# A change to a kernel

A Trainium2 kernel in Tile. Each change is traced through the code before it is run; then its result is given, and at the end why.

## The inputs

From the reference program:

~~~python
kernel_name = 'mk_gnn_preln_d1_gnn_r8_bad59f'
def setup_inputs(seed: int=0):
    np.random.seed(seed)
    _w = jnp.asarray
    def _rec_inputs():
        import jax
        import jax.numpy as jnp
        _gk = jax.random.key(seed)
        x = -0.0003713 + 1 * jax.random.normal(jax.random.fold_in(_gk, 1), (12500, 256), jnp.float32)
        src = jax.random.randint(jax.random.fold_in(_gk, 2), (200000,), 0, 12500, jnp.int32)
        dst = jnp.minimum((12500 * jax.random.uniform(jax.random.fold_in(_gk, 3), (200000,)) ** 2.0).astype(jnp.int32), 99999)
        _o = jnp.argsort(dst, stable=True)
        src = src[_o]
        dst = dst[_o]
        return (x, src, dst)
    x, src, dst = _rec_inputs()
    def _L0_gnn_setup():
        import jax, jax.numpy as jnp
        import numpy as np
        N, HID, HEADS = (6250, 256, 8)
        D = HID // HEADS
        E = 100000
        def _gnn_layer(x, edge_index, Wq, bq, Wk, bk, Wv, bv, Wskip, bskip, gamma, beta):
            n = x.shape[0]
            src, dst = (edge_index[0], edge_index[1])
            q = (x @ Wq + bq).reshape(n, HEADS, D)
            k = (x @ Wk + bk).reshape(n, HEADS, D)
            v = (x @ Wv + bv).reshape(n, HEADS, D)
            logits = jnp.einsum('ehd,ehd->eh', q[dst], k[src]) / jnp.sqrt(jnp.float32(D))
            seg_max = jax.ops.segment_max(logits, dst, num_segments=n)
            expv = jnp.exp(logits - seg_max[dst])
            denom = jax.ops.segment_sum(expv, dst, num_segments=n)
            attn = expv / denom[dst]
            agg = jax.ops.segment_sum(attn[:, :, None] * v[src], dst, num_segments=n)
            out = agg.reshape(n, HID) + (x @ Wskip + bskip)
            h = jax.nn.gelu(out, approximate=False)
            y = x + h
            mu = jnp.mean(y, axis=-1, keepdims=True)
            var = jnp.var(y, axis=-1, keepdims=True)
            return (y - mu) / jnp.sqrt(var + 1e-05) * gamma + beta
        key = jax.random.key(seed)
        ks = jax.random.split(key, 12)
        s = 0.02
        x = jax.random.normal(ks[0], (N, HID), dtype=jnp.float32)
        edge_index = jax.random.randint(ks[1], (2, E), 0, N, dtype=jnp.int64)
        Wq = jax.random.normal(ks[2], (HID, HID), dtype=jnp.float32) * s
        bq = jnp.zeros((HID,), dtype=jnp.float32)
        Wk = jax.random.normal(ks[3], (HID, HID), dtype=jnp.float32) * s
        bk = jnp.zeros((HID,), dtype=jnp.float32)
        Wv = jax.random.normal(ks[4], (HID, HID), dtype=jnp.float32) * s
        bv = jnp.zeros((HID,), dtype=jnp.float32)
        Wskip = jax.random.normal(ks[5], (HID, HID), dtype=jnp.float32) * s
        bskip = jnp.zeros((HID,), dtype=jnp.float32)
        gamma = jnp.ones((HID,), dtype=jnp.float32)
        beta = jnp.zeros((HID,), dtype=jnp.float32)
        return {'x': x, 'edge_index': edge_index, 'Wq': Wq, 'bq': bq, 'Wk': Wk, 'bk': bk, 'Wv': Wv, 'bv': bv, 'Wskip': Wskip, 'bskip': bskip, 'gamma': gamma, 'beta': beta}
    _L0_gnn_all = _L0_gnn_setup()
    _L0_gnn_in = {k: v for k, v in _L0_gnn_all.items() if k in ('Wq', 'bq', 'Wk', 'bk', 'Wv', 'bv', 'Wskip', 'bskip', 'gamma', 'beta')}
    del _L0_gnn_all
    return {'x': x, 'src': src, 'dst': dst, 'L0_gnn_Wq': _L0_gnn_in['Wq'], 'L0_gnn_bq': _L0_gnn_in['bq'], 'L0_gnn_Wk': _L0_gnn_in['Wk'], 'L0_gnn_bk': _L0_gnn_in['bk'], 'L0_gnn_Wv': _L0_gnn_in['Wv'], 'L0_gnn_bv': _L0_gnn_in['bv'], 'L0_gnn_Wskip': _L0_gnn_in['Wskip'], 'L0_gnn_bskip': _L0_gnn_in['bskip'], 'L0_gnn_gamma': _L0_gnn_in['gamma'], 'L0_gnn_beta': _L0_gnn_in['beta']}
~~~

## The kernel

This version passes the check below. Parts that the changes do not touch are left out, as marked.

~~~python
import math
from contextlib import ExitStack
import concourse.bass as bass
import concourse.tile as tile
from concourse import mybir
from concourse._compat import with_exitstack
from concourse.bass import ds
from concourse.masks import make_identity
F32 = mybir.dt.float32
BF16 = mybir.dt.bfloat16
I32 = mybir.dt.int32
AF = mybir.ActivationFunctionType
# ... lines 13 to 17 left out
P = 128
HEADS = 8
# ... lines 20 to 22 left out
S = 8
K = 3
CH = K * P
# ... lines 26 to 39 left out
def gnn_kernel(ctx: ExitStack, tc: tile.TileContext, x, src, dst, Wq, bq, Wk, bk, Wv, bv,
               Wskip, bskip, gamma, beta, out):
    nc = tc.nc
    N, HID = x.shape
    E = src.shape[0]
    D = HID // HEADS
    KC = HID // P
    SUMS = HEADS * (D + 1)
    KV = 2 * HID
    NBLK = N // P + 1
    NP = NBLK * P
    NB = next(n for n in (7, 6, 5, 4, 3, 2, 1) if NBLK % n == 0)
# ... lines 52 to 70 left out
    def weights(t, w):
        return nc.sync.dma_start(t, w.rearrange("(c p) n -> p c n", p=P))
# ... lines 73 to 75 left out
    def pieces(b3, b, scale, places=range(2)):
        with tc.tile_pool(name="pcs", bufs=1) as pool:
# ... lines 78 to 98 left out
    def transposed(pool, psum, h):
        ps = psum.tile([P, KC, P], F32, name="ps_t")
        for c in range(KC):
            nc.tensor.transpose(ps[:, c, :], h[:, c * P:(c + 1) * P], ident)
        hT = pool.tile([P, KC, P], F32, name="hT")
# ... lines 104 to 114 left out
    def project(between):
# ... lines 116 to 123 left out
        with tc.tile_pool(name="proj_c", bufs=1) as cpool, \
                tc.tile_pool(name="proj", bufs=2) as pool, \
                tc.tile_pool(name="proj_ps", bufs=2, space=PSUM) as psum:
            def load(b0, n):
                xt = pool.tile([P, 6, HID], F32, name="x_in", bufs=3)[:, :n, :]
# ... lines 129 to 146 left out
            def prepare(g):
# ... lines 148 to 151 left out
                xt = x_in[g]
# ... lines 153 to 174 left out
            for g, (b0, n) in enumerate(zip(starts, sizes)):
# ... lines 176 to 197 left out
                for b in range(n):
                    hT, turned = transposed(pool, psum, h[:, b, :])
# ... lines 200 to 211 left out
    def queries(q_tab):
        with tc.tile_pool(name="qry", bufs=2) as pool, \
                tc.tile_pool(name="qry_ps", bufs=2, space=PSUM) as psum:
            for b in range(NBLK):
                h = pool.tile([P, HID], F32, name="h_q")
                nc.sync.dma_start(h, h_tab[b * P:(b + 1) * P, :])
                hT, _ = transposed(pool, psum, h)
# ... lines 219 to 226 left out
    def finish(pool, psum, n, xt, sums, weights, h, b_s, bet, o):
# ... lines 228 to 233 left out
        for b in range(n):
            hT, _ = transposed(pool, psum, h[:, b, :])
# ... lines 236 to 253 left out
    NST = -(-(LEN + LEN // 128) // (CH - 1))
# ... lines 255 to 271 left out
    with tc.tile_pool(name="pln", bufs=1) as pool, tc.tile_pool(name="pln_e", bufs=1) as ep, \
            tc.tile_pool(name="pln_ps", bufs=1, space=PSUM) as psum:
        at = []
# ... lines 275 to 286 left out
    with branch.Else():
# ... lines 288 to 291 left out
        with tc.tile_pool(name="gfin", bufs=2) as pool, \
                tc.tile_pool(name="gfin_c", bufs=1) as cpool, \
                tc.tile_pool(name="gfin_ps", bufs=2, space=PSUM) as psum:
# ... lines 295 to 298 left out
            for b0 in range(0, NBLK, NB):
                xt = pool.tile([P, NB, HID], F32, name="x_f")
                sums = pool.tile([P, NB, SUMS], F32, name="sums")
# ... lines 302 to 311 left out
                for t, tab, w in ((sums, gtab, SUMS), (h, h_tab, HID)):
                    nc.sync.dma_start(t, tab[b0 * P:(b0 + NB) * P, :w]
                                      .rearrange("(b p) d -> p b d", p=P))
                s4 = sums.rearrange("p b (h d) -> p b h d", h=HEADS)
                finish(pool, psum, NB, xt, s4[:, :, :, :D], s4[:, :, :, D], h, b_s, bet, o)
# ... lines 317 to 344 left out
def early_rows(tc, pool, psum, src, n, NST, ident, late):
# ... lines 346 to 348 left out
    nc.sync.dma_start(rows_i, bass.AP(tensor=src.tensor,
                                      offset=src.offset + EARLY * STEP + (K - 1) * P - 1,
# ... lines 351 to 353 left out
    ps = psum.tile([P, K, NST], F32, name="ps_i")
    late(nc.tensor.transpose(ps[:, 0, :n], rows_f, ident[:n, :n]))
    at = pool.tile([P, n], I32, name="rows_at")
    nc.vector.tensor_copy(at, ps[:, 0, :n])
    return at
def gather_early(nc, pool, x, at, x_early):
    n, _, HID = x_early.shape
# ... lines 361 to 371 left out
def make_plan(tc, pool, ep, psum, src, dst, N, LEN, NST, SLACK, NT, dram, ident, flag, idx, d0_row,
              slot_row, e_tab, pen_tab, products, early):
# ... lines 374 to 397 left out
    gathers = early()
# ... lines 399 to 421 left out
    step = pool.tile([NST, 1], F32, name="step")
    nc.gpsimd.iota(step, pattern=[[0, 1]], base=0, channel_multiplier=STEP,
                   allow_small_or_imprecise_dtypes=True)
    at = pool.tile([NST, S], F32, name="at_f")
# ... lines 426 to 441 left out
    for s in range(S):
        ps = psum.tile([P, K, NST], F32, name="ps_i")
        for j in range(K):
# ... lines 445 to 458 left out
    turn = pool.tile([NST, S], F32, name="turn")
    nc.vector.tensor_tensor(turn, df[:, :, CH - 1], last, op=OP.min)
    nc.vector.tensor_sub(turn, turn, d0)
# ... lines 462 to 466 left out
    line = pool.tile([1, 2, S], F32, name="line")
# ... lines 468 to 498 left out
    nc.vector.tensor_scalar(full, done, float(P), None, op0=OP.is_ge)
# ... lines 500 to 550 left out
    ps = psum.tile([1, 3, P], F32, name="ps_w")
# ... lines 552 to 566 left out
    slot = pool.tile([NST, CH], F32, name="slot_n")
    nc.gpsimd.iota(slot, pattern=[[1, CH]], base=0, channel_multiplier=0,
                   allow_small_or_imprecise_dtypes=True)
# ... lines 570 to 586 left out
    pen = pool.tile([NST, S, CH + 1], F32, name="pen", tag="sch")
    nc.vector.memset(pen[:, :, 0:1], -BIG)
    nc.vector.memset(pen[:, :, CH:], -BIG)
    nc.vector.tensor_tensor(pen[:, :, 1:CH], dl[:, :, 1:], dl[:, :, :CH - 1], op=OP.is_equal)
    nc.vector.tensor_scalar(pen[:, :, 1:CH], pen[:, :, 1:CH], BIG, -BIG, op0=OP.mult,
                            op1=OP.add)
    for i in range(2):
        nc.gpsimd.dma_start(pen_tab[:, i], pen)
# ... lines 595 to 602 left out
    row(5, lambda t: nc.vector.tensor_tensor(t, dl, turn[:, :, None].to_broadcast([NST, S, CH]),
# ... lines 604 to 613 left out
    ps = psum.tile([2, P], F32, name="ps_w")
# ... lines 615 to 628 left out
def make_near(tc, near, near_n, late):
    nc = tc.nc
    wide = S * WN
    with tc.tile_pool(name="near", bufs=1) as pool:
# ... lines 633 to 687 left out
def walk_streams(tc, N, HID, NST, KL, many, ident, idx, d0_row, slot_row, near, near_n, e_tab, pen_tab, h_tab,
# ... lines 689 to 691 left out
    KV = kv_tab.shape[1]
    SUMS = HID + HEADS
    D = HID // HEADS
    SH = S * HEADS
    KC = HID // P
# ... lines 697 to 700 left out
    def keep(ins):
        before = latest.get(ins.ins.engine)
        if before is not None:
            tc.add_manual_dep(ins.ins, before, mybir.DependencyInfo(
                mybir.DependencyClass.NoSync, mybir.DependencyReason.DATA), reason="kept order")
        latest[ins.ins.engine] = ins.ins.name
        return ins
    def loaded(a, most):
        return nc.values_load_multi_w_load_instructions(
            a, engines=[SP], min_val=0, max_val=most,
            skip_runtime_bounds_check_because=IN_RANGE)[1]
    class Pair:
        own, depth = "", 2
        def __init__(self, pool, m, ps_h, ps_o, keep):
            self.pool, self.m, self.ps_h, self.ps_o, self.keep = pool, m, ps_h, ps_o, keep
        def places(self):
# ... lines 717 to 726 stand in the diff
            rows = loaded(slot_row[0:1, self.m, 2:4], S * NT - P)
            for b, (node, row) in enumerate(zip(nodes, rows)):
                self.keep(nc.sync.dma_start(self.sums[:, b, :], tab[ds(row, P), :]))
                self.keep(nc.sync.dma_start(self.x[:, b, :], x[ds(node, P), :]))
                self.keep(nc.sync.dma_start(self.h[:, b, :], h_tab[ds(node, P), :]))
        def divisors(self):
            self.den = self.pool.tile([P, 2, HEADS], F32, name="den")
            self.keep(nc.vector.tensor_scalar(self.den, self.sums[:, :, :HEADS], 1e-30, None,
                                              op0=OP.max))
            self.keep(nc.vector.reciprocal(self.den, self.den))
        def turn(self):
            ps = self.ps_h()
            for b in range(2):
# ... lines 740 to 748 stand in the diff
                self.den[:, :, :, None].to_broadcast([P, 2, HEADS, D])))
        def skip(self):
            self.ps = self.ps_o()
            self.keep(nc.tensor.matmul(self.ps, one_row, b_s3, start=True, stop=False,
                                       skip_group_check=True))
            for b in range(2):
                for c in range(KC):
                    self.keep(nc.tensor.matmul(self.ps[:, b, :], self.hT[:, b, c, :], w_s[:, c, :],
                                               start=False, stop=False, skip_group_check=True))
# ... lines 758 to 763 left out
        def stats(self):
            self.keep(nc.vector.tensor_add(self.g, self.g, self.h))
            st = self.pool.tile([P, 2, 6], F32, name="st")
            self.mv = self.pool.tile([P, 2, 2], F32, name="mv" + self.own, bufs=self.depth)
            for b in range(2):
                self.keep(nc.vector.bn_stats(st[:, b, :], self.g[:, b, :]))
            for b in range(2):
                self.keep(nc.vector.bn_aggr(self.mv[:, b, :], st[:, b, :]))
        def root(self):
            self.rstd = self.pool.tile([P, 2], F32, name="rstd" + self.own, bufs=self.depth)
            self.keep(nc.scalar.activation(self.rstd, self.mv[:, :, 1], AF.Sqrt, bias=eps))
# ... lines 775 to 795 left out
        def store(self, b):
            if b == 0 and not self.own:
                self.nodes = loaded(slot_row[0:1, self.m, 0:2], N - P)
            self.keep(nc.sync.dma_start(out[ds(self.nodes[b], P), :], self.y[:, b, :]))
    class Last(Pair):
        own, depth = "_l", 4
        def __init__(self, pool, m, room, ps_h, ps_o, keep):
            Pair.__init__(self, pool, m, ps_h, ps_o, keep)
            self.room = room
        def places(self):
            room = self.room
            self.sums = room[:, :2 * SUMS].rearrange("p (b d) -> p b d", b=2)
# ... lines 808 to 815 stand in the diff
            for b, node in enumerate(self.nodes):
                self.keep(nc.sync.dma_start(self.x[:, b, :], x[ds(node, P), :]))
                self.keep(nc.sync.dma_start(self.h[:, b, :], h_tab[ds(node, P), :]))
        def find_sums(self):
            self.rows = loaded(slot_row[0:1, self.m, 2:4], S * NT - P)
        def fetch_sums(self):
            for b, row in enumerate(self.rows):
                self.keep(nc.sync.dma_start(self.sums[:, b, :], tab[ds(row, P), :]))
    rest = []
    with ExitStack() as es:
        def pool_of(name, bufs, **kw):
            return es.enter_context(tc.tile_pool(name=name, bufs=bufs, **kw))
        one = pool_of("wk1", 1)
        gath = pool_of("gath", 6)
        early = pool_of("early", 3)
        hold = pool_of("hold", 2)
        hot = pool_of("hot", 2)
        work = pool_of("work", 2)
        fin = pool_of("fin", 2)
        qe_ps = pool_of("qe_ps", 2, space=PSUM)
        hot_ps = pool_of("hot_ps", 2, space=PSUM)
        xt_ps = pool_of("xt_ps", 1, space=PSUM)
        ag_ps = pool_of("ag_ps", 1, space=PSUM)
        ones = one.tile([P, 1], F32, name="ones")
        nc.vector.memset(ones, 1.0)
        low0 = one.tile([SH, 1], F32, name="low0")
# ... lines 842 to 851 left out
        def table_of(function):
            keep(nc.scalar.activation(dummy[:, 1:2], dummy[:, 0:1], function))
        def tiles_of(c):
            return KL if c == NST - 1 else K
        step = [dict() for _ in range(NST + 3)]
        def where(s):
            return (0, NARROW[s], WNN) if s in NARROW else (s // 2 - 1, s % 2 * WN, WN)
        def prefetch(c):
            g = step[c]
            g["et"] = early.tile([6 * S, CH], BF16, name="et")
# ... lines 862 to 873 stand in the diff
        def turn_windows(c, part):
            g = step[c]
            tiles = (range(1), range(1, 3))[part]
            ps = hot_ps.tile([P, 2, KC, P], F32, name="ps_hot")[:, :len(tiles)]
            for b, i in enumerate(tiles):
                for k in range(KC):
                    keep(nc.tensor.transpose(ps[:, b, k, :], g["hw"][:, i, k * P:(k + 1) * P],
                                             ident))
            g["hwT"] = hold.tile([P, 2, KC, P], F32, name="hwT", bufs=1)[:, :len(tiles)]
            keep(nc.scalar.copy(g["hwT"], ps))
        def queries(c, part):
            g = step[c]
            if part == 0:
                g["qw"] = hold.tile([P, 3, HID], F32, name="qw")
# ... lines 888 to 892 left out
            for b in range(n):
                for k in range(KC):
                    keep(nc.tensor.matmul(ps[:, b, :], g["hwT"][:, b, k, :], w_q[:, k, :],
                                          start=False, stop=k == KC - 1, skip_group_check=True))
            keep(nc.scalar.copy(g["qw"][:, tiles, :], ps))
        def gather(c, j):
            t = gath.tile([P, S, KV], F32, name="kv")
            for s in range(1 if is_early(c) and j == K - 1 else 0, S):
# ... lines 901 to 903 left out
            step[c].setdefault("kv", []).append(t)
        def gather_next(c, j):
            if c + 2 < NST and j < tiles_of(c + 2):
                gather(c + 2, j)
        def is_early(c):
            return EARLY <= c < NST - 1
        def early_fetch(c):
            if is_early(c):
                step[c]["xe"] = hold.tile([P, HID], F32, name="xe")
                keep(nc.sync.dma_start(step[c]["xe"], x_early[c - EARLY]))
        def early_stats(c):
            g = step[c]
            st = hold.tile([P, 6], F32, name="st_e")
            g["mv"] = hold.tile([P, 2], F32, name="mv_e")
            g["rs"] = hold.tile([P, 2], F32, name="rs_e")
            keep(nc.vector.bn_stats(st, g["xe"]))
            keep(nc.vector.bn_aggr(g["mv"], st))
        def early_root(c):
            g = step[c]
            keep(nc.scalar.activation(g["rs"][:, 0:1], g["mv"][:, 1:2], AF.Sqrt, bias=eps))
        def early_normal(c):
            g = step[c]
            keep(nc.vector.reciprocal(g["rs"][:, 0:1], g["rs"][:, 0:1]))
            keep(nc.vector.scalar_tensor_tensor(g["rs"][:, 1:2], g["mv"][:, 0:1], -1.0,
                                                g["rs"][:, 0:1], op0=OP.mult, op1=OP.mult))
            keep(nc.scalar.activation(g["xe"], g["xe"], AF.Relu, scale=g["rs"][:, 0:1],
                                      bias=g["rs"][:, 1:2]))
        def early_turn(c):
            g = step[c]
            ps = hot_ps.tile([P, 2, KC, P], F32, name="ps_hot")[:, 0]
            for k in range(KC):
                keep(nc.tensor.transpose(ps[:, k, :], g["xe"][:, k * P:(k + 1) * P], ident))
            g["xT"] = hold.tile([P, KC, P], F32, name="xT_e", bufs=1)
            keep(nc.scalar.copy(g["xT"], ps))
        def early_project(c):
            g = step[c]
            ps = hot_ps.tile([P, 2 * HID], F32, name="ps_hot")
            keep(nc.tensor.matmul(ps, one_row, b_kv3.rearrange("o b d -> o (b d)"), start=True,
                                  stop=False, skip_group_check=True))
            for k in range(KC):
                keep(nc.tensor.matmul(ps, g["xT"][:, k, :], w_kv[:, k, :], start=False,
                                      stop=k == KC - 1, skip_group_check=True))
            keep(nc.scalar.copy(g["kv"][K - 1][:, 0, :], ps))
# ... lines 947 to 954 left out
        def hot_n(c, j):
            n = near_n.shape[1]
            if j == 0:
                step[c]["to_n"] = hot.tile([P, K, n], F32, name="to_n", bufs=1)
            ps = hot_ps.tile([P, S * WN], F32, name="ps_hot")[:, :n]
            keep(nc.tensor.matmul(ps, step[c]["et"][:, j * P:(j + 1) * P], near_n, start=True,
                                  stop=True))
            keep(nc.scalar.activation(step[c]["to_n"][:, j, :], ps, AF.Relu, scale=-1.0,
                                      bias=ones))
        def spread(c, j, half):
            g = step[c]
            ps = qe_ps.tile([P, 2, 2, HID], F32, name="ps_qe")
            for a in range(2):
                for b in range(2):
                    r = slice(b * WN, (b + 1) * WN)
                    keep(nc.tensor.matmul(ps[:, b, a, :],
                                          g["to_e"][r, 2 * half + a, j * P:(j + 1) * P],
                                          g["qw"][r, (half + a) * half, :], start=True, stop=True))
            g["qe", half] = ps
        def times(c, j, half):
            g = step[c]
            k = g["kv"][j][:, 4 * half:4 * half + 4, :HID].rearrange("p (a b) d -> p a b d", a=2)
            keep(nc.vector.tensor_tensor(k, g["qe", half].rearrange("p b a d -> p a b d"), k,
                                         op=OP.mult))
        def total(c, j):
            g = step[c]
            if j == 0:
                g["L"] = work.tile([P, K, SH], F32, name="L")
            keep(nc.vector.tensor_reduce(g["L"][:, j, :].rearrange("p (s h) -> p s h", s=S),
                                         g["kv"][j][:, :, :HID].rearrange(
                                             "p s (h d) -> p s h d", h=HEADS),
                                         AX.X, OP.add))
        def turn(c, j):
            g = step[c]
            if j == 0:
                g["xt"] = xt_ps.tile([P, 512], F32, name="ps_x")
            keep(nc.tensor.transpose(g["xt"][:SH, j * P:(j + 1) * P], g["L"][:, j, :], ident))
            if j == 0:
                keep(nc.scalar.copy(g["xt"][:SH, 0:1],
                                    low0 if c == 0 else step[c - 1]["M"][:, CH - 1:]))
        def maxima(c):
            g = step[c]
            n = tiles_of(c) * P
            X, R, pen = g["xt"][:SH, :n], g["xt"][SH:, :n], g["pen"]
            M = g["M"] = work.tile([SH, CH], F32, name="M")[:, :n]
            W = g["W"] = work.tile([SH, CH], F32, name="W", bufs=1)[:, :n]
            keep(nc.vector.tensor_tensor_scan(R, pen[:SH, :n], X, -BIG, op0=OP.add, op1=OP.max))
            keep(nc.vector.tensor_tensor_scan(mirrored(M, 0, n), mirrored(pen[SH:, :], 1, n),
                                              mirrored(R, 0, n), -BIG, op0=OP.add, op1=OP.max))
            keep(nc.vector.tensor_tensor(W, X, M, op=OP.subtract))
# ... lines 1005 to 1018 stand in the diff
                                    g["w"][:, j, :].rearrange("p (s h) -> p s h", s=S)))
        def weigh(c, j):
            g = step[c]
            t = g["vw"][j]
            wj = g["w"][:, j, :].rearrange("p (s h) -> p s h", s=S)
            keep(nc.vector.tensor_tensor(
                t[:, :, HEADS:].rearrange("p s (h d) -> p s h d", h=HEADS),
                wj[:, :, :, None].to_broadcast([P, S, HEADS, D]),
                g["kv"][j][:, :, HID:].rearrange("p s (h d) -> p s h d", h=HEADS), op=OP.mult))
            if j == 0:
                keep(nc.vector.tensor_tensor(t[:, :, :HEADS], wj, wden[c % 2], op=OP.mult))
        def add_up(c, i, tiles=range(K)):
            g = step[c]
            streams = [s for s in range(S) if where(s)[0] == i]
            if tiles[0] == 0:
                g["ps", i] = (hot_ps.tile([P, 2 * HID], F32, name="ps_hot")
                              if i == 1 or i == 2 and c > NST - 3 else
                              ag_ps.tile([P, 2 * HID], F32, name="ps_a"))[:, :SUMS]
            ps = g["ps", i]
            for j in tiles:
                for s in streams:
                    _, at, w = where(s)
                    keep(nc.tensor.matmul(ps[at:at + w, :],
                                          g["to_n"][:, j, i * P + at:i * P + at + w],
                                          g["vw"][j][:, s, :], start=j == 0,
                                          stop=j == tiles_of(c) - 1, skip_group_check=True))
            if tiles[-1] < tiles_of(c) - 1:
                return
            if i == 0:
                g["sums"] = work.tile([P, 3, SUMS], F32, name="sums_w", bufs=1)
                g["nodes"] = nodes(c)
            keep(nc.scalar.copy(g["sums"][:, i, :], ps))
            if c + 1 < NST:
                for s in streams:
                    at = where(s)[1]
                    keep(nc.scalar.copy(step[c + 1]["kv"][0][0:1, s, HID - HEADS:],
                                        ps[at:at + 1, :]))
            for s in streams:
                _, at, w = where(s)
                keep(nc.sync.dma_start(table[s, ds(g["nodes"][s], USED[w]), :],
                                       g["sums"][at + 1:at + 1 + USED[w], i, :]))
        due = {}
        for m in range(NPAIR):
            due.setdefault(min(NST, FIN_FIRST + m * FIN_RATE // 32), []).append(m)
        assert all(len(ms) == 1 for c, ms in due.items() if c < NST)
        rest = due.get(NST - 1, []) + due.get(NST, [])
        extra = [m for m in rest if m >= SURE]
        rest = [m for m in rest if m < SURE]
        prefetch(0)
# ... lines 1068 to 1089 stand in the diff
            hot_e(1, i)
        for j in range(K - 1):
            for half in range(2):
                times(0, j, half)
                spread(0, j + 1, half)
            total(0, j)
            if j == 0:
                nc.vector.memset(step[0]["kv"][0][0:1, :, HID - HEADS:], 0.0)
            turn(0, j)
        assert len(rest) <= 4
        lasts, banks = [], {}
        def room(i):
            if i % 2 == 0:
                room.tile = gath.tile([P, S, KV], F32, name="kv").rearrange("p s d -> p (s d)")
            half = S * KV // 2
            return room.tile[:, i % 2 * half:i % 2 * half + half]
# ... lines 1106 to 1111 left out
        def last(i):
            if i < len(rest):
                lasts.append(Last(fin, rest[i], room(i),
                                  lambda: hot_ps.tile([P, 2, KC, P], F32, name="ps_hot"),
                                  bank(i), keep))
                lasts[i].fetch_rows()
        pair = before = None
        for c in range(NST - 1):
            pair_next = None
            if c in due:
                pair_next = Pair(fin, due[c][0],
                                 lambda: hot_ps.tile([P, 2, KC, P], F32, name="ps_hot"),
# ... lines 1124 to 1146 stand in the diff
                pair.turn()
                pair.divisors()
# ... lines 1149 to 1172 stand in the diff
            if pair:
                pair.add()
            if c + 2 < NST:
# ... lines 1176 to 1227 stand in the diff
        c = NST - 1
        for j in range(tiles_of(c)):
            if tiles_of(c) == K and j < 2:
                times(c, K - 1, j)
            hot_n(c, j)
            if tiles_of(c) == K and j == 1:
                total(c, K - 1)
        if tiles_of(c) == K:
            turn(c, K - 1)
        maxima(c)
        if pair:
            table_of(AF.Gelu)
            pair.divisors()
            pair.divide()
        if before:
            before.factors()
        turn_back(c)
        weights(c)
        weigh(c, 0)
        if pair:
            pair.add()
            pair.gelu()
        if before:
            before.normal()
            before.shifted()
        for p in lasts[:1]:
            p.turn()
        for j in range(1, tiles_of(c) - 1):
            weigh(c, j)
        for i in range(3):
            add_up(c, i, range(tiles_of(c) - 1))
        weigh(c, tiles_of(c) - 1)
        for p in lasts:
            p.find_sums()
        for i in range(3):
            add_up(c, i, range(tiles_of(c) - 1, tiles_of(c)))
        for p in lasts[:1]:
            p.skip()
        if before:
            before.scale()
        for p in lasts:
            p.fetch_sums()
        if pair:
            pair.stats()
            pair.root()
            pair.factors()
            pair.normal()
            pair.shifted()
            pair.scale()
            table_of(AF.Gelu)
        for p in lasts[1:]:
            p.turn()
            p.skip()
        for p in (before, pair):
            if p:
                p.store(0)
                p.store(1)
# ... lines 1285 to 1289 left out
        table_of(AF.Sqrt)
        for i in range(len(lasts) + 2):
            if i < len(lasts):
                lasts[i].stats()
                lasts[i].root()
# ... lines 1295 to 1298 left out
            if i > 1:
                lasts[i - 2].scale()
                lasts[i - 2].store(0)
                lasts[i - 2].store(1)
        if extra:
            with tc.If(many > 0):
                for m in extra:
                    p = Pair(fin, m, lambda: hot_ps.tile([P, 2, KC, P], F32, name="ps_hot"),
                             lambda: ag_ps.tile([P, 2 * HID], F32, name="ps_a").rearrange(
                                 "p (b d) -> p b d", b=2), lambda ins: ins)
                    for stage in (p.fetch, p.turn, p.skip, p.divisors, p.divide, p.add, p.gelu,
                                  p.stats, p.root, p.factors, p.normal, p.shifted, p.scale):
                        stage()
                    for b in range(2):
                        p.store(b)
def walk_partitions(tc, src, dst, N, NP, HID, ident, flag, q_tab, kv_tab, table, dram):
    nc = tc.nc
    E = src.shape[0]
    KV = kv_tab.shape[1]
    D = HID // HEADS
    SUMS = HID + HEADS
    ROW = SUMS + HEADS
    T = 8
# ... lines 1322 to 1325 left out
    SC = HEADS * (T + 1)
    sorted_d = dram.tile([P * C, 2], I32, name="sorted_d")
    walk = ExitStack()
    edge = walk.enter_context(tc.tile_pool(name="edge", bufs=1))
    dst_i = load_edges(nc, edge, dst, E, C, N, "dst_g")
    src_i = load_edges(nc, edge, src, E, C, 0, "src_g")
    with tc.tile_pool(name="zero", bufs=1) as pool:
# ... lines 1333 to 1339 left out
        nc.vector.memset(first0[:, :SUMS], 0.0)
        nc.vector.memset(first0[:, SUMS:], -BIG)
# ... lines 1342 to 1345 left out
    same = edge.tile([P, C], F32, name="same")
    slot = edge.tile([P, C], I32, name="slot")
    label = edge.tile([P, 2], F32, name="label")
    with tc.tile_pool(name="prep", bufs=1) as pool:
# ... lines 1350 to 1364 left out
    PEN = []
    for i in range(2):
        pen = edge.tile([P, SC + 1], F32, name=f"pen{i}")
        nc.vector.memset(pen, -BIG)
        PEN.append(pen)
    gath = walk.enter_context(tc.tile_pool(name="gath", bufs=3))
    acc = walk.enter_context(tc.tile_pool(name="acc", bufs=4))
    small = walk.enter_context(tc.tile_pool(name="small", bufs=3))
    loaded = {}
    def gather(c):
        qt = gath.tile([P, T, HID], F32, name="qt")
        kvt = gath.tile([P, T, KV], F32, name="kvt")
# ... lines 1377 to 1387 left out
    for c in range(NCHUNK):
# ... lines 1389 to 1391 left out
        X = small.tile([P, HEADS, T + 1], F32, name="X")
        if c:
            nc.scalar.copy(X[:, :, 0], prev_m[:, :, T])
# ... lines 1395 to 1399 left out
        pen = PEN[c % 2]
        nc.scalar.activation(
            pen[:, :SC].rearrange("p (h t) -> p h t", h=HEADS)[:, :, 1:],
            same[:, None, c * T:(c + 1) * T].to_broadcast([P, HEADS, T]), AF.Copy,
            scale=BIG, bias=-BIG)
        R = small.tile([P, HEADS, T + 1], F32, name="R")
        M = small.tile([P, HEADS, T + 1], F32, name="M")
        nc.vector.tensor_tensor_scan(R.rearrange("p h t -> p (h t)"), pen[:, :SC],
                                     X.rearrange("p h t -> p (h t)"), -BIG,
                                     op0=OP.add, op1=OP.max)
        nc.vector.tensor_tensor_scan(mirrored(M, 0, SC), mirrored(pen, 1, SC), mirrored(R, 0, SC),
                                     -BIG, op0=OP.add, op1=OP.max)
        W = small.tile([P, HEADS, T + 1], F32, name="W")
        nc.vector.tensor_sub(W, X, M)
        nc.scalar.activation(W, W, AF.Exp)
        A = acc.tile([P, T + 1, ROW], F32, name="A")
        if c:
            nc.vector.tensor_mul(heads(A[:, 0, :SUMS]), heads(prev_a[:, T, :SUMS]),
                                 W[:, :, 0:1].to_broadcast([P, HEADS, D + 1]))
        else:
            nc.vector.memset(A[:, 0, :SUMS], 0.0)
        a4 = A[:, 1:, :SUMS].rearrange("p t (h d) -> p t h d", h=HEADS)
        w3 = W[:, :, 1:].rearrange("p h t -> p t h")
# ... lines 1423 to 1425 left out
        nc.scalar.copy(a4[:, :, :, D], w3)
        nc.scalar.copy(A[:, 1:, SUMS:], M[:, :, 1:].rearrange("p h t -> p t h"))
        for j in range(T):
            t = c * T + j
            nc.vector.scalar_tensor_tensor(A[:, j + 1, :SUMS], A[:, j, :SUMS], same[:, t:t + 1],
                                           A[:, j + 1, :SUMS], op0=OP.mult, op1=OP.add)
# ... lines 1432 to 1440 left out
    with tc.tile_pool(name="mrg", bufs=1) as pool, \
            tc.tile_pool(name="mrg_ps", bufs=1, space=PSUM) as psum:
# ... lines 1443 to 1451 left out
        ps = psum.tile([P, 2, P], F32, name="ps_lab")
# ... lines 1453 to 1458 left out
        pen = pool.tile([P, 2, 2, P], F32, name="mpen")
        nc.vector.tensor_scalar(pen, eq, BIG, -BIG, op0=OP.mult, op1=OP.add)
        best = pool.tile([P, 2, 2, HEADS], F32, name="best")
        wide = pool.tile([P, HEADS, P], F32, name="wide")
        for j in range(2):
            mT = psum.tile([P, HEADS, P], F32, name="ps_m")
            for h in range(HEADS):
                nc.tensor.transpose(mT[:, h, :],
                                    part[j][:, SUMS + h:SUMS + h + 1].to_broadcast([P, P]), ident)
            for i in range(2):
                nc.vector.tensor_tensor(wide, mT, pen[:, i, j, None, :].to_broadcast([P, HEADS, P]),
# ... lines 1470 to 1472 left out
        scaled = pool.tile([P, 2, SUMS], F32, name="scaled")
        for i in range(2):
            nc.vector.tensor_max(fac[:, i], best[:, i, 0], best[:, i, 1])
            nc.vector.tensor_sub(fac[:, i], part[i][:, SUMS:], fac[:, i])
        nc.scalar.activation(fac, fac, AF.Exp)
        for i in range(2):
            nc.vector.tensor_mul(heads(scaled[:, i]), heads(part[i][:, :SUMS]),
                                 fac[:, i, :, None].to_broadcast([P, HEADS, D + 1]))
        tri = pool.tile([P, 2, P], F32, name="tri")
        step = pool.tile([P, P], F32, name="step")
        nc.gpsimd.iota(step, pattern=[[-1, P]], base=0, channel_multiplier=1,
                       allow_small_or_imprecise_dtypes=True)
# ... lines 1485 to 1487 left out
        before = pool.tile([P, 2, P], F32, name="before")
        for i in range(2):
            nc.vector.tensor_mul(before[:, 0], eq[:, i, 0], tri[:, i])
            nc.vector.tensor_mul(before[:, 1], eq[:, i, 1], tri[:, 0])
            nc.vector.tensor_reduce(prior[:, i:i + 1], before, AX.XY, OP.max)
# ... lines 1493 to 1496 left out
        for i in range(2):
            ps = psum.tile([P, SUMS], F32, name=f"ps_sum{i}")
# ... lines 1499 to 1501 left out
            nc.vector.tensor_copy(row[:, :SUMS], ps)
            nc.vector.memset(row[:, SUMS:], 0.0)
# ... lines 1504 to 1508 left out
def sort_edges(tc, src_i, dst_i, sorted_d, ident, nblk):
    nc = tc.nc
    C = dst_i.shape[1]
    with tc.tile_pool(name="srt", bufs=1) as one, tc.tile_pool(name="srt2", bufs=2) as two, \
            tc.tile_pool(name="srt_ps", bufs=1, space=PSUM) as psum:
# ... lines 1514 to 1516 left out
        step = one.tile([P, P], F32, name="s_step")
        nc.gpsimd.iota(step, pattern=[[1, P]], base=0, channel_multiplier=-1,
                       allow_small_or_imprecise_dtypes=True)
        above = one.tile([P, P], F32, name="above")
        below = one.tile([P, P], F32, name="below")
        nc.vector.tensor_scalar(above, step, 0.0, None, op0=OP.is_gt)
        nc.vector.tensor_scalar(below, step, 0.0, None, op0=OP.is_lt)
# ... lines 1524 to 1547 left out
        with tc.For_i(0, C, 1) as i:
            _, _, ps = one_hot(i)
# ... lines 1550 to 1552 left out
        nc.tensor.matmul(ps_a, above, base, start=True, stop=True)
# ... lines 1554 to 1560 left out
        with tc.For_i(0, C, 1) as i:
# ... lines 1562 to 1568 left out
            nc.scalar.copy(hlT, ps_t[:, 0, :])
# ... lines 1570 to 1578 left out
            at = two.tile([P, 1], I32, name="at")
            nc.vector.tensor_add(at, pos[:, 0:1], pos[:, 1:2])
            nc.vector.tensor_add(base, base, ps)
            pair = two.tile([P, 2], I32, name="pair")
            nc.vector.tensor_copy(pair[:, 0:1], src_i[:, ds(i, 1)])
            nc.vector.tensor_copy(pair[:, 1:2], dst_i[:, ds(i, 1)])
            nc.gpsimd.indirect_dma_start(
                out=sorted_d[:, :], out_offset=bass.IndirectOffsetOnAxis(ap=at[:, :1], axis=0),
                in_=pair, in_offset=None)
# ... lines 1588 to 1612 left out
~~~

## The check

Each version is built for the chip and then run in the instruction-level simulator with its race detector on. The run must end, and the outputs must be finite and agree with the reference within bounds. A version can fail by a data race, a semaphore race, a deadlock, NaN or inf, wrong values, a read of memory that it has not written, or a refusal by the build. The simulator fills memory that was never written with NaN and refuses most reads of bytes that still belong to an earlier tile. Tile gives a tile its slot at its first write; tiles of one tag take their slots in the order in which the code first writes them, while other ready work may be reordered; a deadlock over slots is found when the kernel is built.

## Change 1, to the kernel above

~~~diff
--- before.py
+++ after.py
@@ -717,10 +717,9 @@
             self.sums = self.pool.tile([P, 2, SUMS], F32, name="sums")
             self.x = self.pool.tile([P, 2, HID], F32, name="x_f")
             self.h = self.pool.tile([P, 2, HID], F32, name="h")
-            self.o = self.pool.tile([P, 2, HID], F32, name="o")
             self.g = self.sums.rearrange("p b d -> p (b d)")[:, :2 * HID].rearrange(
                 "p (b d) -> p b d", b=2)
-            self.y = self.o
+            self.y = self.x
         def fetch(self):
             self.places()
             nodes = loaded(slot_row[0:1, self.m, 0:2], N - P)
@@ -740,9 +739,12 @@
                 for c in range(KC):
                     self.keep(nc.tensor.transpose(ps[:, b, c, :], self.h[:, b, c * P:(c + 1) * P],
                                                   ident))
-            self.hT = self.pool.tile([P, 2, KC, P], F32, name="hT")
+            self.hT = self.pool.tile([P, 2, KC, P], F32, name="hT", bufs=1)
             self.keep(nc.scalar.copy(self.hT, ps))
+        def quotients(self):
+            self.o = self.pool.tile([P, 2, HID], F32, name="o", bufs=1)
         def divide(self):
+            self.quotients()
             self.keep(nc.vector.tensor_mul(
                 self.o.rearrange("p b (h d) -> p b h d", h=HEADS),
                 self.sums[:, :, HEADS:].rearrange("p b (h d) -> p b h d", h=HEADS),
@@ -808,8 +810,10 @@
             self.x = room[:, 2 * SUMS:2 * SUMS + 2 * HID].rearrange("p (b d) -> p b d", b=2)
             self.h = room[:, 2 * SUMS + 2 * HID:2 * SUMS + 4 * HID].rearrange(
                 "p (b d) -> p b d", b=2)
-            self.o = self.g = self.sums[:, :, HEADS:]
+            self.g = self.sums[:, :, HEADS:]
             self.y = self.x
+        def quotients(self):
+            self.o = self.g
         def fetch_rows(self):
             self.places()
             self.nodes = loaded(slot_row[0:1, self.m, 0:2], N - P)
@@ -862,12 +866,12 @@
             keep(nc.sync.dma_start(g["et"], e_tab[c]))
         def penalties(c):
             g = step[c]
-            g["pen"] = early.tile([P, CH + 1], F32, name="pen", bufs=2)
+            g["pen"] = early.tile([P, CH + 1], F32, name="pen", bufs=1)
             keep(nc.sync.dma_start(g["pen"], bass.AP(
                 tensor=pen_tab.tensor, offset=pen_tab.offset + c * 2 * S * (CH + 1),
                 ap=[[CH + 1, 2 * S], [0, HEADS], [1, CH + 1]])))
         def windows(c):
-            hw = step[c]["hw"] = hold.tile([P, 3, HID], F32, name="hw")
+            hw = step[c]["hw"] = hold.tile([P, 3, HID], F32, name="hw", bufs=1)
             for s, node in enumerate(nodes(c)):
                 i, at, w = where(s)
                 keep(nc.sync.dma_start(hw[at:at + w, i, :], h_tab[ds(node, w), :]))
@@ -1005,14 +1009,16 @@
             keep(nc.scalar.activation(W, W, AF.Exp))
         def turn_back(c):
             g = step[c]
-            g["w"] = g["xt"][:, :K * SH].rearrange("p (k n) -> p k n", k=K)
-            for j in range(tiles_of(c)):
-                keep(nc.tensor.transpose(g["w"][:, j, :], g["W"][:, j * P:(j + 1) * P],
+            n = tiles_of(c)
+            ps = g["xt"][:, :K * SH].rearrange("p (k n) -> p k n", k=K)
+            for j in range(n):
+                keep(nc.tensor.transpose(ps[:, j, :], g["W"][:, j * P:(j + 1) * P],
                                          ident[:SH, :SH]))
+            g["w"] = work.tile([P, K, SH], F32, name="w", bufs=1)
+            keep(nc.scalar.copy(g["w"][:, :n, :], ps[:, :n, :]))
         def weights(c):
             g = step[c]
-            g["vw"] = [work.tile([P, S, SUMS], F32, name="vw", bufs=K - 1) for _ in range(K - 1)]
-            g["vw"] += [t[:, :, HID - HEADS:] for t in g["kv"][K - 1:]]
+            g["vw"] = [work.tile([P, S, SUMS], F32, name="vw", bufs=K) for _ in range(K)]
             keep(nc.scalar.copy(wden[c % 2][0:1], g["kv"][0][0:1, :, HID - HEADS:HID]))
             for j in range(1, tiles_of(c)):
                 keep(nc.scalar.copy(g["vw"][j][:, :, :HEADS],
@@ -1068,22 +1074,18 @@
         penalties(0)
         windows(0)
         prefetch(1)
-        penalties(1)
         for c in range(2):
             for j in range(tiles_of(c)):
                 gather(c, j)
-            if c == 0:
-                windows(1)
-                prefetch(2)
-        early_fetch(2)
         for i in range(S // 2):
             hot_e(0, i)
         for c in range(2):
             for part in range(2):
                 turn_windows(c, part)
                 queries(c, part)
+            windows(c + 1)
+            prefetch(2) if c == 0 else early_fetch(2)
             if c == 0:
-                windows(2)
                 for half in range(2):
                     spread(0, 0, half)
         for i in range(S // 2):
@@ -1124,23 +1126,33 @@
                                  lambda: ag_ps.tile([P, 2 * HID], F32, name="ps_a").rearrange(
                                      "p (b d) -> p b d", b=2),
                                  keep)
-            if c + 3 < NST:
-                windows(c + 3)
-            if is_early(c + 1):
-                early_normal(c + 1)
+            for half in range(2):
+                times(c, K - 1, half)
+                spread(c + 1, 0, half)
+            total(c, K - 1)
+            turn(c, K - 1)
+            if c:
+                weigh(c - 1, K - 1)
+                gather_next(c - 1, K - 1)
             if before:
                 before.factors()
                 before.normal()
-            for half in range(2):
-                times(c, K - 1, half)
-                spread(c + 1, 0, half)
-                hot_n(c, half)
-            total(c, K - 1)
-            hot_n(c, 2)
+            if is_early(c + 1):
+                early_normal(c + 1)
+            if c + 2 < NST:
+                turn_windows(c + 2, 0)
+            if c:
+                add_up(c - 1, 0, range(K - 1, K))
+                add_up(c - 1, 1)
+            maxima(c)
+            if c:
+                add_up(c - 1, 2)
+            turn_back(c)
+            for j in range(K):
+                hot_n(c, j)
+            weights(c)
             if before:
                 before.shifted()
-            turn(c, K - 1)
-            if before:
                 before.scale()
                 before.store(0)
             if pair:
@@ -1149,24 +1161,19 @@
                 pair.skip()
             if is_early(c + 1):
                 early_turn(c + 1)
-            if c + 2 < NST:
-                turn_windows(c + 2, 0)
-            maxima(c)
-            turn_back(c)
-            weights(c)
             for half in range(2):
                 times(c + 1, 0, half)
                 spread(c + 1, 1, half)
             total(c + 1, 0)
+            weigh(c, 0)
+            gather_next(c, 0)
             if pair:
                 table_of(AF.Gelu)
                 pair.divide()
-            weigh(c, 0)
-            gather_next(c, 0)
+            if before:
+                before.store(1)
             if pair_next:
                 pair_next.fetch()
-            if before:
-                before.store(1)
             if c == NST - 2:
                 for i in range(4):
                     last(i)
@@ -1176,52 +1183,50 @@
                 queries(c + 2, 0)
             if pair:
                 pair.gelu()
-            if is_early(c + 1):
-                early_project(c + 1)
+            turn(c + 1, 0)
             if c + 2 < NST:
                 turn_windows(c + 2, 1)
                 hot_e(c + 2, 0)
                 queries(c + 2, 1)
                 for i in range(1, S // 2):
                     hot_e(c + 2, i)
-            weigh(c, 1)
-            gather_next(c, 1)
-            add_up(c, 0, range(K - 1))
-            weigh(c, 2)
-            if pair or is_early(c + 2):
-                table_of(AF.Sqrt)
-            add_up(c, 0, range(K - 1, K))
-            if c + 2 < NST:
-                penalties(c + 2)
-            if c + 3 < NST:
-                prefetch(c + 3)
-            early_fetch(c + 3)
-            add_up(c, 1)
-            turn(c + 1, 0)
-            add_up(c, 2)
-            gather_next(c, 2)
-            if c == NST - 2 and pair_next:
-                pair_next.turn()
-                pair_next.skip()
-            if is_early(c + 2):
-                early_stats(c + 2)
-            if pair:
-                pair.stats()
-            if is_early(c + 2):
-                early_root(c + 2)
-            if pair:
-                pair.root()
-            if pair or is_early(c + 2):
-                table_of(AF.Exp)
+            if is_early(c + 1):
+                early_project(c + 1)
             for half in range(2):
                 times(c + 1, 1, half)
                 if tiles_of(c + 1) == K:
                     spread(c + 1, K - 1, half)
             total(c + 1, 1)
-            if tiles_of(c + 1) < K:
-                turn(c + 1, 1)
-            if tiles_of(c + 1) == K:
-                turn(c + 1, 1)
+            turn(c + 1, 1)
+            weigh(c, 1)
+            gather_next(c, 1)
+            add_up(c, 0, range(K - 1))
+            penalties(c + 1)
+            if c + 3 < NST:
+                prefetch(c + 3)
+                windows(c + 3)
+            early_fetch(c + 3)
+            if c == NST - 2:
+                weigh(c, K - 1)
+                add_up(c, 0, range(K - 1, K))
+                add_up(c, 1)
+                if pair_next:
+                    pair_next.turn()
+                    pair_next.skip()
+            if pair or is_early(c + 2):
+                table_of(AF.Sqrt)
+            if pair:
+                pair.stats()
+            if is_early(c + 2):
+                early_stats(c + 2)
+            if pair:
+                pair.root()
+            if is_early(c + 2):
+                early_root(c + 2)
+            if pair or is_early(c + 2):
+                table_of(AF.Exp)
+            if c == NST - 2:
+                add_up(c, 2)
             before, pair = pair, pair_next
             if c > 1:
                 step[c - 2] = None
~~~

### Trace

1. Hunks in order.
- a. `Pair.places`: tile `o` removed, `self.y = self.x` (tag `x_f`, pool `fin`, 2 slots).
- b. `hT` goes to `bufs=1`; `quotients` makes `o` with `bufs=1` inside `divide`.
- c. `Last`: `o = g` moves into `quotients`.
- d. `pen` and `hw` go to `bufs=1`.
- e. `turn_back`: weights are copied from PSUM `ps_x` into a new SBUF tile `w`, `bufs=1`; `vw` becomes K=3 separate tiles and no longer aliases `kv[2]`.
- f. Prologue: `penalties(1)` removed; `windows(c + 1)` follows the queries of c.
- g. Loop: `weigh(c-1, 2)`, `gather_next(c-1, 2)` and three `add_up(c-1, ...)` calls move into trip c; `hot_n`, `turn`, `penalties(c + 1)`, `windows(c + 3)` move; for `c == NST - 2` the deferred work is done in the same trip too.

2. Tile generates the semaphores; no explicit wait is removed. `keep` chains each instruction behind the previous kept one on its engine, so per-engine order follows the code. The open questions are slot cycles, stale values and duplicated work.

3. Duplicate work at `c == NST - 2`. That trip runs deferred work for c-1 = NST-3 at its head and for NST-2 at its end. The loop `range(NST - 1)` ends there, so no trip repeats step NST-2's `add_up`. `gather_next(NST-2, 2)` is omitted, and would do nothing since `c + 2 < NST` fails. Each step is summed once.

4. The carry. `add_up(c-1, i)` ends with a copy into `step[c]["kv"][0][0:1, s, HID - HEADS:]`, columns 248..511. Columns 248..255 are also K columns that `times(c, 0)` overwrites and `total(c, 0)` reads. Both are traced in trip c-1, before the deferred copies in trip c. Readers of the carry are `weights(c)` (`wden` copy) and `weigh(c, 0)`; all three `add_up(c - 1, ...)` stand before `weights(c)`. For c=0 the prologue memset supplies it. For the tail, trip NST-2 traces `total(c + 1, 0)` before its `add_up` calls. Order is right at both ends.

5. `ps_x` (`xt_ps`, 1 slot). `turn(c + 1, 0)` now comes before `weigh(c, 1)`. With `w` in SBUF, the last accessor of `xt(c)` is the scalar copy in `turn_back(c)`, traced earlier. `maxima(c)` reads X and R before it. `turn(c, 2)` at the head of trip c precedes `maxima(c)`. `step[c - 1]["M"]` has 2 slots and is read by `turn(c+1, 0)` as M(c), already written. The copy PSUM to SBUF on ScalarE in fp32 is legal.

6. `w` (1 slot). w(c) is first written in `turn_back(c)`; last reader of w(c-1) is `weigh(c - 1, K - 1)`, traced earlier in the trip. In the tail, `weigh(NST-2, 2)` is in the last trip. Only `[:, :n]` is copied and only j < n is read. No cycle.

7. `vw` (3 slots). `weights(c)` makes three tiles; vw[1], vw[2] are first written there, vw[0] in `weigh(c, 0)`. All readers of step c-1's tiles are `add_up(c-1, 0..2)`, before `weights(c)`, so all three slots can be free. First-write order is 1, 2, 0, as it was 1, 0 before. In the tail with KL < 3, vw[2] is never written or read; how the builder treats an untouched tile is not stated in the Trainium skill, and the tail is reached last.

8. `to_n` (1 slot). `hot_n(c, 0)` now follows `add_up(c - 1, 2)`, the last reader of to_n(c-1). It needs `et(c)`: 3 slots, `prefetch(c + 3)` at trip end waits on et(c), whose readers `hot_n(c)` are earlier. Closed by trace order.

9. PSUM accumulators. `ps_a` has 1 slot. `add_up(c, 0, range(K - 1))` opens it at the end of trip c and it stays live until `add_up(c, 0, range(2,3))` in trip c+1. Does another `ps_a` user fall between? `pair.skip()` in trip c+1 comes after `add_up(c, 2)`; `pair.add`/`gelu` (lines 758 to 763 left out) are traced before the next `add_up(c+1, 0, ...)`. `add_up(c-1, 2)` takes `ps_a` after i=0 is evacuated; i=1 uses `ps_hot`. In trip NST-2, `pair_next.skip()` follows the i=0 evacuation and holds `ps_a` into the tail; `add_up(NST-2, 2)` uses `ps_hot` since `c > NST - 3`. At that trip's head `add_up(NST-3, 2)` uses `ps_a`, before `pair.skip()`. Tail `add_up(c, 0)` follows `pair.gelu()`. The tile keeps its own bank, so no foreign `start=True` clears its bits.

10. `kv` (6 slots). Steps 0 and 1 fill all six. `gather(c+2, j)` needs kv(c, j) freed: j=0 after `weigh(c, 0)`, j=1 after `weigh(c, 1)`, j=2 after `weigh(c, 2)` in trip c+1's head. So gather(c+1, 2) is traced in trip c, before `early_project(c + 1)` indexes `kv[K - 1]`, and before `times(c+1, 2)` in trip c+1. Python indices exist.

11. `kv` at trip NST-2, where `last(i)` takes rooms of tag `kv`. Live at that point: kv(NST-2, 1), kv(NST-2, 2), and kv(NST-1, j) for j < KL; with KL = 3, `gather(NST-1, 2)` was traced at this trip's head. kv(NST-2, 0) is freed. In the old order gather(NST-1, 2) was also traced earlier, giving the same live set. With KL = 3 a second room waits on `weigh(c, 1)` while holding the sync queue. New between them on VectorE: `times(c + 1, 1)`, `total`, needing gathers and PE work only; `pair.add`, `hot_e` and `turn_windows` are skipped or fed by earlier DMAs. `penalties(c+1)` sits behind on sync but is read only in the tail. No cycle found.

12. `hw`, `hwT`, `pen` (1 slot). Prologue: windows(1) follows turn_windows(0, 1); windows(2) follows turn_windows(1, 1). Loop: `windows(c + 3)` follows `turn_windows(c + 2, 1)`. `turn_windows(c + 2, 0)` writes `hwT` early; its reader `queries(c + 2, 0)` precedes the next `hwT` write. `penalties(c + 1)` follows `maxima(c)`; pen(0) comes from the prologue, pen(NST-1) from the last trip. `xe` has 2 slots: `early_fetch(c+3)` needs xe(c+1), last read in `early_turn(c + 1)`.

13. Pair tiles. `x_f` now lives until `store(1)`; `before.store(1)` moved ahead of `pair_next.fetch()`, so only `pair` and `pair_next` hold slots. `hT` in the tail: `lasts[0].turn()` follows the pair's skip; its own skip precedes `lasts[1].turn()`. `o`: written in `divide`; readers are in left-out lines, as is whether x is read after y is first written. `Last` already uses `y = x` through the same methods, which are shared code, so x cannot be needed after y is written unless sums-specific lines differ; lines 775 to 795 are left out.

14. Space per partition. Added: vw 8×264×4 = 8448 B, w 768 B: 9216 B. Freed: `o` 2048, `hT` 2048, `pen` 1568 (1540 padded to a multiple of 32), `hw` 3072: 8736 B. Net about +500 B; the total cannot be formed.

15. `step[c - 2] = None` at the end of trip c leaves step[c-1]; trip c+1 needs step[c] only. `sums_w` (1 slot): first written at i=0 in trip c+1, earlier DMAs out of it are traced a trip before.

16. Weighing. No slot cycle, stale read or duplicate sum follows from the printed lines. The riskiest new access is the `ps_a` group held open across the trip boundary, closed by `pair.skip()` standing after `add_up(c - 1, 2)`. Remaining risk is the 500 B growth and an unseen slot cycle. The forecast is a pass.

Verdict before the run: it passes the check (chance of passing: 66 in 100).

### Result

The version passed the check. It also gave the right result on a Trainium2 chip.

## Why change 1 passed

A near version deadlocked:

~~~text
DeadlockException: Deadlock detected!
Tile x_f_6543 (needed by I-6556, InstDMACopy from kernel.py::729) is waiting for a slot of tag 'x_f' (without tag= or offset=, a tile's tag is its name) of pool 'fin' (bufs=2); all of that tag's slots are held by x_f_5832, x_f_6173.
Tile kv_6719 (needed by I-6722, InstDMACopy from kernel.py::905) is waiting for a slot of tag 'kv' (without tag= or offset=, a tile's tag is its name) of pool 'gath' (bufs=5); all of that tag's slots are held by kv_6144, kv_6250, kv_6348, kv_6514, kv_6621.
If the tiles on a line above must be live at the same time, raise bufs= for their tag or give some of them another tag.
[cut]
~~~

From that version to this one:

~~~diff
--- before.py
+++ after.py
@@ -831,5 +831,5 @@
             return es.enter_context(tc.tile_pool(name=name, bufs=bufs, **kw))
         one = pool_of("wk1", 1)
-        gath = pool_of("gath", 5)
+        gath = pool_of("gath", 6)
         early = pool_of("early", 3)
         hold = pool_of("hold", 2)
@@ -1171,8 +1171,8 @@
                 table_of(AF.Gelu)
                 pair.divide()
+            if before:
+                before.store(1)
             if pair_next:
                 pair_next.fetch()
-            if before:
-                before.store(1)
             if c == NST - 2:
                 for i in range(4):
~~~

The tightest place is tag `x_f` in pool `fin`, which has 2 slots. With `self.y = self.x` the tile now lives until `store(1)` has read `self.y[:, b, :]`, so `before`, `pair` and `pair_next` would need three slots if they overlapped.

Both the store and the fetch are `nc.sync.dma_start` calls wrapped in `keep`, whose `add_manual_dep` chains each instruction behind the previous kept one on its engine. That rule comes from the code.

The changed version traces `before.store(1)` ahead of `pair_next.fetch()`, so one slot is released before the third tile's first write.

The near version has the two calls the other way round. The fetch waits for a slot, and the store that would free it is chained behind the fetch. This matches the message: `x_f_6543`, needed by the DMA I-6556, waits with both slots held by `x_f_5832` and `x_f_6173`, likely the tiles of `before` and `pair`. Tile finds such a cycle while building, so no program results.

In the kernel before the change, the fetch also preceded `store(1)`. It was safe there because `y` was the separate tile `o`, so the store did not hold `x_f`.

The message's second wait concerns `kv`, of which the passing version keeps 6 slots and the near version 5; this is the other line in which the two differ. Whether that wait is an independent cycle or follows from the first was not run.

The trace in hindsight. The forecast was right. Step 13 decided it: "`before.store(1)` moved ahead of `pair_next.fetch()`, so only `pair` and `pair_next` hold slots". Step 16 named the open `ps_a` group as riskiest; the near run points at `x_f` instead. Step 15 does not hold as worded for trip `NST - 2`: there step `NST - 2` first writes `sums_w` in that same trip, after the DMAs out of step `NST - 3`'s tile at the trip's head, so the order is still safe. The space sum recounts: 8448 + 768 = 9216 added, 2048 + 2048 + 1568 + 3072 = 8736 freed (`pen` padded to a multiple of 32 B), net 480 B. Step 13 rested on left-out lines for the readers of `o` and x; step 9 for `add` and `gelu`; step 11 for the gather sources; step 7 left the untouched `vw` tile open. The pass settles the space growth, the slot cycles and the reuse of x as y for these inputs.

To carry over. When an output is aliased onto an input tile, as in `self.y = self.x`, recount the live tiles of that tag up to the last store. Where the code chains one queue's instructions in order, check that the store which frees a slot stands before the load that needs it.
